# A change to a kernel

A Trainium2 kernel in raw Bass. Each change is traced through the code before it is run; then its result is given, and at the end why.

## The inputs

From the reference program:

~~~python
kernel_name = 'mk_sandwich_d1_jaxref_r4_ce00f2'
~~~

The reference program's inputs, by name, type and shape:

~~~text
L0_attn_x: float32 [8, 1024, 256]
L0_attn_norm_w: float32 [256]
L0_attn_in_proj_w: float32 [3080, 256]
L0_attn_conv_w: float32 [2560, 4]
L0_attn_conv_b: float32 [2560]
L0_attn_dt_bias: float32 [8]
L0_attn_A_log: float32 [8]
L0_attn_D_skip: float32 [8]
L0_attn_gnorm_w: float32 [512]
L0_attn_out_proj_w: float32 [256, 512]
L0_ffn_W_up: float32 [1024, 256]
L0_ffn_W_down: float32 [256, 1024]
L0_ffn_W_q: float32 [512, 256]
L0_ffn_keys: float32 [4, 64, 2, 64]
L0_ffn_down_embed: float32 [1024, 256]
L0_ffn_up_embed: float32 [1024, 256]
~~~

## The kernel

This version passes the check below. Parts that the changes do not touch are left out, as marked.

~~~python
from contextlib import ExitStack
import concourse.bass as bass
from concourse import mybir
P = 128
ALU = mybir.AluOpType
ACT = mybir.ActivationFunctionType
BF16 = mybir.dt.bfloat16
F32 = mybir.dt.float32
U32 = mybir.dt.uint32
AX_X = mybir.AxisListType.X
D = 256
DK = D // P
HEADS = 8
HD = 64
G = 128
INNER = HEADS * HD
XBC = INNER + 2 * HEADS * G
PROJ = INNER + XBC + HEADS
TAPS = 4
CHUNK = 128
CH = 2
TOK = CH * CHUNK
TILES = XBC // P
PAIRS = TILES // 2
XP, BP = INNER // TOK, HEADS // 2
FF = 1024
FT = FF // P
EXPERTS = 1024
ET = EXPERTS // P
RH = 4
KEYS = 64
XD = EXPERTS // KEYS
TOP = 8
CAND = [(0, 1, 8), (1, 1, 4), (2, 2, 2), (4, 4, 1)]
NC = sum(r * n for _, r, n in CAND)
EPS = 1e-5
MASKED = -1.0e30
FLT_MAX = 3.4028234e38
class Sig:
    def __init__(self, sem, per=1):
        self.sem, self.per = sem, per
    def at(self, group, k=0):
        return group * self.per + k + 1
def later(group):
    return not (isinstance(group, int) and group == 0)
class Steps:
    def __init__(self):
        self.n = 0
    def one(self):
        self.n += 1
        return 1
    def restart(self):
        self.n = 0
def sandwich(nc, x, in_wT, norm_w, conv_w, conv_b, dt_bias, A_log, D_skip, gnorm_w, out_wT,
             upT, downT, wq, keysT, down_eT, up_e, out):
    NG = x.shape[0] // TOK
    SEQ = 1024 // TOK
    xv = x.rearrange("(g c p) d -> g p c d", c=CH, p=P)
    ov = out.rearrange("(g c p) d -> g p c d", c=CH, p=P)
    with ExitStack() as ctx:
        def sb(name, shape, dt=F32):
            return ctx.enter_context(nc.sbuf_tensor(name, shape, dt))
        def sem(name):
            return ctx.enter_context(nc.semaphore(name))
        def sig(name, per=1):
            return Sig(sem(name), per)
# ... lines 67 to 132 left out
        DX = sb("DX", [P, INNER])
# ... lines 134 to 136 left out
        H = sb("H", [P, INNER])
        zs = sb("zs", [P, CH, INNER])
        yv = sb("yv", [P, CH, INNER])
        ssq = sb("ssq", [P, CH])
        yT = sb("yT", [P, INNER])
        v = sb("v", [P, CH, D])
        x1 = sb("x1", [P, CH, D])
        x1_late = sb("x1_late", [P, CH, D])
        h2T = sb("h2T", [P, DK, TOK])
        hid = sb("hid", [P, FT, TOK])
        sim = sb("sim", [P, CH, 2, RH, KEYS])
        s8 = sb("s8", [P, CH, 2, RH, TOP])
        i8 = sb("i8", [P, CH * RH, TOP], U32)
        i8b = sb("i8b", [P, CH * RH, TOP], BF16)
        ee = sb("ee", [P, CH * RH, XD + KEYS + 2 * TOP])
        prod = sb("prod", [P, CH * RH, NC])
        p8 = sb("p8", [P, CH * RH, TOP])
        chosen = sb("chosen", [P, CH * RH, NC])
        psel = sb("psel", [P, CH * RH, NC])
        den = sb("den", [P, CH * RH])
        rden = sb("rden", [P, CH, RH])
        cmask = sb("cmask", [P, CH * RH, TOP])
        clz = sb("clz", [P, CH, RH, NC])
        cls = sb("cls", [P, RH, NC])
        clsum = sb("clsum", [P, CH])
        last_a = sb("last_a", [P, 1])
        Em = sb("Em", [P, CH * RH, XD, KEYS])
        W = sb("W", [P, EXPERTS])
        WT = sb("WT", [P, ET, P])
# ... lines 166 to 170 left out
        banks = [ctx.enter_context(nc.psum_tensor(f"bank{i}", [P, 512], F32)) for i in range(6)]
        ring, pairb, yb, f0 = banks[0:2], banks[2:4], banks[4], banks[5]
        fA = ctx.enter_context(nc.psum_tensor("products", [P, EXPERTS], F32))
# ... lines 174 to 181 left out
        own_dve, own_act, own_pool = sem("own_dve"), sem("own_act"), sem("own_pool")
        arrived_dve, arrived_act, arrived_pool = sem("arrived_dve"), sem("arrived_act"), sem("arrived_pool")
# ... lines 184 to 195 left out
        Xdt_done, Xw_done, DX_done = sig("Xdt_done", CH), sig("Xw_done", CH), sig("DX_done", CH)
        S_ps, H_scaled, H_done, H_kept = sig("S_ps", CH), sig("H_scaled", CH), sig("H_done", CH), sig("H_kept")
        bounds_done = sig("bounds_done")
        Yn_ps, Yn_read = sig("Yn_ps", CH), sig("Yn_read", CH)
        y_done, sq_done = sig("y_done", CH), sig("sq_done", CH)
        yT_ps, yT_sb = sig("yT_ps", CH), sig("yT_sb", CH)
        rooty, out_ps, out_read = sig("rooty"), sig("out_ps", CH), sig("out_read")
        stats3, root3, stats4, root4 = sig("stats3"), sig("root3"), sig("stats4"), sig("root4")
        h2_done, h2T_ps, h2T_sb, xres_read = sig("h2_done"), sig("h2T_ps"), sig("h2T_sb"), sig("xres_read")
        sim_ps, sim_sb = sig("sim_ps", CH), sig("sim_sb", CH)
        A_ps = sig("A_ps", CH)
        up_ps, up_done = sig("up_ps", FT // 2), sig("up_done", FT // 2)
        earg_done, ee_done = sig("earg_done"), sig("ee_done")
        E_done, P_done, Zs_done = (sig(n, CH * RH) for n in ("E_done", "P_done", "Zs_done"))
        Z_done = sig("Z_done", CH * RH)
        clz_done, cls_done = sig("clz_done", CH), sig("cls_done", CH)
        W_part, W_done = sig("W_part", CH * (RH - 1)), sig("W_done", CH)
        WT_ps, WT_sb = sig("WT_ps", 2 * CH), sig("WT_sb", 2 * CH)
        out_part, f_ps, f_sb, x1_kept = sig("out_part"), sig("f_ps"), sig("f_sb"), sig("x1_kept")
        down_ps = sig("down_ps", CH)
        statsf, rootf, o_done = sig("statsf"), sig("rootf"), sig("o_done")
        block = ctx.enter_context(nc.Block())
        def bc(ap, axis, n):
            return ap.unsqueeze(axis).to_broadcast([*ap.shape[:axis], n, *ap.shape[axis:]])
        def heads3(ap):
            return ap.rearrange("p (h d) -> p h d", h=HEADS)
# ... lines 222 to 239 left out
            def rows_of(g, more):
                if later(g):
                    sp.wait_ge(xres_read.sem, xres_read.at(g - 1))
                sp.dma_start(x_res[:], xv[g]).then_inc(xres_loaded, 16)
                if more:
                    sp.wait_ge(x_read.sem, x_read.at(g))
                    sp.dma_start(x_in[:], xv[g + 1]).then_inc(x_loaded, 16)
            def store(e):
                sp.wait_ge(o_done.sem, o_done.at(e))
                sp.dma_start(ov[e], f[:]).then_inc(stored, 16)
# ... lines 250 to 260 left out
        def _(pool):
# ... lines 262 to 289 left out
            def mixer_norm(g):
                pool.wait_ge(stats1.sem, stats1.at(g))
                pool.sem_inc(arrived_pool, 1)
                nc.gpsimd.tensor_scalar(ve[:, 0:CH], mv1[:, :, 1], EPS, None, ALU.add).then_inc(own_pool, own.one())
                nc.gpsimd.tensor_scalar(ve[:, CH:], mv1[:, :, 1], 1.0 + EPS, EPS * EPS, ALU.mult, ALU.add)\
                    .then_inc(own_pool, own.one())
# ... lines 296 to 306 left out
            def mixer_halo(g):
                pool.wait_ge(halo_kept.sem, halo_kept.at(g))
                if later(g):
                    pool.wait_ge(conv_done.sem, conv_done.at(g - 1, TILES - 1))
                nc.gpsimd.tensor_tensor(halo_sum[:], halo[:], cw[:, :, 0:1].to_broadcast([P, TILES, TAPS - 1]), ALU.mult)\
                    .then_inc(own_pool, own.one())
                nc.gpsimd.tensor_tensor(halo_part[:], halo[:, :, 1:], cw[:, :, 1:2].to_broadcast([P, TILES, TAPS - 2]),
                                        ALU.mult).then_inc(own_pool, own.one())
                pool.wait_ge(own_pool, own.n)
                nc.gpsimd.tensor_tensor(halo_sum[:, :, 0:2], halo_sum[:, :, 0:2], halo_part[:], ALU.add)\
                    .then_inc(own_pool, own.one())
                pool.wait_ge(own_pool, own.n)
                nc.gpsimd.tensor_tensor(halo_part[:, :, 0:1], halo[:, :, 2:3], cw[:, :, 2:3], ALU.mult)\
                    .then_inc(own_pool, own.one())
                pool.wait_ge(own_pool, own.n)
                nc.gpsimd.tensor_tensor(halo_sum[:, :, 0:1], halo_sum[:, :, 0:1], halo_part[:, :, 0:1], ALU.add)\
                    .then_inc(halo_summed.sem, 1)
            def mixer_dt_abs(g):
                pool.wait_ge(dt_sb.sem, dt_sb.at(g))
                nc.gpsimd.tensor_tensor(dt0[:], dtp[:], bc(head_c[:, 0, :], 1, CH), ALU.add)\
                    .then_inc(own_pool, own.one())
                pool.wait_ge(own_pool, own.n)
                nc.gpsimd.tensor_scalar(dt2[:], dt0[:], 0.0, 2.0, ALU.max, ALU.mult).then_inc(own_pool, own.one())
                pool.wait_ge(own_pool, own.n)
                nc.gpsimd.tensor_tensor(dt1[:], dt2[:], dt0[:], ALU.subtract).then_inc(dt_abs.sem, 1)
            def mixer_dt(g):
                pool.wait_ge(dte_done.sem, dte_done.at(g))
                pool.sem_inc(arrived_pool, 1)
                nc.gpsimd.tensor_scalar(dt1[:], dte[:], 2.0, None, ALU.add).then_inc(own_pool, own.one())
                pool.wait_ge(own_pool, own.n)
                nc.gpsimd.tensor_tensor(dts[:], dt1[:], minus1[:], ALU.pow).then_inc(own_pool, own.one())
                pool.wait_ge(own_pool, own.n)
                nc.gpsimd.tensor_tensor(dt1[:], dts[:], dte[:], ALU.mult).then_inc(own_pool, own.one())
                pool.wait_ge(own_pool, own.n)
                nc.gpsimd.tensor_tensor(dte2[:], dt1[:], dt1[:], ALU.mult).then_inc(own_pool, own.one())
                pool.wait_ge(own_pool, own.n)
                nc.gpsimd.tensor_scalar(dta[:], dte2[:], 2.0 / 17, 2.0 / 15, ALU.mult, ALU.add)\
                    .then_inc(own_pool, own.one())
                for n in (13, 11, 9, 7, 5, 3, 1):
                    pool.wait_ge(own_pool, own.n)
                    nc.gpsimd.tensor_tensor(dta[:], dta[:], dte2[:], ALU.mult).then_inc(own_pool, own.one())
                    pool.wait_ge(own_pool, own.n)
                    nc.gpsimd.tensor_scalar(dta[:], dta[:], 2.0 / n, None, ALU.add).then_inc(own_pool, own.one())
                pool.wait_ge(own_pool, own.n)
                nc.gpsimd.tensor_tensor(dta[:], dta[:], dt1[:], ALU.mult).then_inc(own_pool, own.one())
                nc.gpsimd.tensor_scalar(dt2[:], dt2[:], 0.5, None, ALU.mult).then_inc(own_pool, own.one())
                pool.wait_ge(own_pool, own.n)
                if later(g):
                    pool.wait_ge(Xw_done.sem, Xw_done.at(g - 1, CH - 1))
                nc.gpsimd.tensor_tensor(dts[:], dta[:], dt2[:], ALU.add).then_inc(own_pool, own.one())
                pool.wait_ge(own_pool, own.n)
                if later(g):
                    pool.wait_ge(rows_ps.sem, rows_ps.at(g - 1, 2 * CH - 1))
                nc.gpsimd.tensor_tensor(da[:], dts[:], bc(neg_a[:], 1, CH), ALU.mult).then_inc(da_done.sem, 1)
            def mixer_cum(g):
                pool.wait_ge(cum_sb.sem, cum_sb.at(g))
                nc.gpsimd.tensor_tensor(cum[:, 1], cum[:, 2], cum[:, 0], ALU.subtract).then_inc(own_pool, own.one())
                if later(g):
                    pool.wait_ge(decay_done.sem, decay_done.at(g - 1, 2 * CH - 1))
                pool.wait_ge(own_pool, own.n)
                pool.sem_inc(arrived_pool, 1)
                nc.gpsimd.tensor_scalar(ncum[:], cum[:, 0], -1.0, None, ALU.mult).then_inc(cum_diff.sem, 1)
            def mixer_keep(g):
                pool.wait_ge(bounds_done.sem, bounds_done.at(g))
                if later(g):
                    pool.wait_ge(H_done.sem, H_done.at(g - 1, CH - 1))
                    pool.wait_ge(Yi_ps.sem, Yi_ps.at(g - 1, CH - 1))
                pool.sem_inc(arrived_pool, 1)
                nc.gpsimd.tensor_scalar(H[:], H[:], keep[:, 0:1], keep[:, 1:2], ALU.min, ALU.max)\
                    .then_inc(H_kept.sem, 1)
            def mixer_scale(g, c):
                pool.wait_ge(X_sb.sem, X_sb.at(g, c))
                if c or later(g):
                    pool.wait_ge(Yn_ps.sem, Yn_ps.at(g, c - 1))
                pool.wait_ge(da_done.sem, da_done.at(g))
                nc.gpsimd.tensor_tensor(heads3(Xdt[:]), heads3(Xt[:]), bc(dts[:, c, :], 2, HD), ALU.mult)\
                    .then_inc(Xdt_done.sem, 1)
                pool.wait_ge(Xdt_done.sem, Xdt_done.at(g, c))
                pool.wait_ge(ecum_done.sem, ecum_done.at(g))
                if c or later(g):
                    pool.wait_ge(S_ps.sem, S_ps.at(g, c - 1))
                nc.gpsimd.tensor_tensor(heads3(Xw[:]), heads3(Xdt[:]), bc(ecum[:, 1, c, :], 2, HD), ALU.mult)\
                    .then_inc(Xw_done.sem, 1)
            def mixer_decay(g, c):
                if c == 0:
                    pool.wait_ge(H_kept.sem, H_kept.at(g))
                else:
                    pool.wait_ge(H_done.sem, H_done.at(g, c - 1))
                pool.wait_ge(ecum_done.sem, ecum_done.at(g))
                pool.wait_ge(Yi_ps.sem, Yi_ps.at(g, c))
                nc.gpsimd.tensor_tensor(heads3(H[:]), heads3(H[:]), bc(ecum[:, 2, c, :], 2, HD), ALU.mult)\
                    .then_inc(H_scaled.sem, 1)
            def mixer_skip(g, c):
                pool.wait_ge(X_sb.sem, X_sb.at(g, c))
                if c or later(g):
                    pool.wait_ge(Yn_ps.sem, Yn_ps.at(g, c - 1))
                nc.gpsimd.tensor_tensor(DX[:].rearrange("p (h d) -> p h d", h=HEADS),
                                        Xt[:].rearrange("p (h d) -> p h d", h=HEADS),
                                        bc(head_c[:, 2, :], 2, HD), ALU.mult).then_inc(DX_done.sem, 1)
            def mixer_root_y(g):
                pool.wait_ge(sq_done.sem, sq_done.at(g, CH - 1))
                pool.sem_inc(arrived_pool, 1)
                nc.gpsimd.tensor_scalar(vey[:], ssq[:], 1.0 / INNER, EPS, ALU.mult, ALU.add)\
                    .then_inc(own_pool, own.one())
                pool.wait_ge(own_pool, own.n)
                nc.gpsimd.tensor_tensor(rsy[:], vey[:], half_neg[:, 0:CH], ALU.pow).then_inc(rooty.sem, 1)
            def tail_root(t, stats, mv, scratch, dst, done):
                pool.wait_ge(stats.sem, stats.at(t))
                pool.sem_inc(arrived_pool, 1)
                nc.gpsimd.tensor_scalar(scratch[:], mv[:, :, 1], EPS, None, ALU.add).then_inc(own_pool, own.one())
                pool.wait_ge(own_pool, own.n)
                nc.gpsimd.tensor_tensor(dst[:], scratch[:], half_neg[:, 0:CH], ALU.pow).then_inc(done.sem, 1)
            def tail_root4(t):
                pool.wait_ge(stats4.sem, stats4.at(t))
                if later(t):
                    pool.wait_ge(h2_done.sem, h2_done.at(t - 1))
                pool.sem_inc(arrived_pool, 1)
                nc.gpsimd.tensor_scalar(ve4[:], mv3[:, :, 1], EPS, None, ALU.add).then_inc(own_pool, own.one())
                nc.gpsimd.tensor_scalar(neg_mean4[:], mv3[:, :, 0], -1.0, None, ALU.mult).then_inc(own_pool, own.one())
                pool.wait_ge(own_pool, own.n)
                nc.gpsimd.tensor_tensor(rs4[:], ve4[:], half_neg[:, 0:CH], ALU.pow).then_inc(own_pool, own.one())
                pool.wait_ge(own_pool, own.n)
                nc.gpsimd.tensor_tensor(shift4[:], rs4[:], neg_mean4[:], ALU.mult).then_inc(root4.sem, 1)
            def weigh(e, c, *heads):
                for h in heads:
                    k = c * RH + h
                    if h == 0:
                        pool.wait_ge(ee_done.sem, ee_done.at(e))
                    if later(e):
                        pool.wait_ge(W_part.sem, W_part.at(e - 1, c * (RH - 1) + max(h - 1, 0)))
                    nc.gpsimd.tensor_tensor(Em[:, k], bc(ee[:, k, 0:XD], 2, KEYS),
                                            bc(ee[:, k, XD:XD + KEYS], 1, XD), ALU.mult).then_inc(E_done.sem, 1)
            def collect(e, c, *heads):
                flat = [Em[:, c * RH + h].rearrange("p a b -> p (a b)") for h in range(RH)]
                for h in heads:
                    if h == 1:
                        pool.wait_ge(Zs_done.sem, Zs_done.at(e, c * RH))
                        if c or later(e):
                            pool.wait_ge(WT_ps.sem, WT_ps.at(e, 2 * (c - 1) + 1))
                    pool.wait_ge(Zs_done.sem, Zs_done.at(e, c * RH + h))
                    if h >= 2:
                        pool.wait_ge(W_part.sem, W_part.at(e, c * (RH - 1) + h - 2))
                    nc.gpsimd.tensor_tensor(W[:], flat[0] if h == 1 else W[:], flat[h], ALU.add)\
                        .then_inc(W_part.sem, 1)
                    if h == RH - 1:
                        pool.wait_ge(cls_done.sem, cls_done.at(e, c))
                        pool.wait_ge(W_part.sem, W_part.at(e, c * (RH - 1) + RH - 2))
                        nc.gpsimd.tensor_tensor(W[:, EXPERTS - 1:], W[:, EXPERTS - 1:], clsum[:, c:c + 1], ALU.add)\
                            .then_inc(W_done.sem, 1)
            def do_group(g, e, f, n):
                a, b, c = g is not None, e is not None, f is not None
                if a:
                    mixer_dt_abs(g)
                if b:
                    tail_root4(e)
                if c:
                    collect(f, 0, 2, 3)
                if a:
                    mixer_dt(g)
                    mixer_keep(g)
                if c:
                    collect(f, 1, 1, 2, 3)
                if a:
                    mixer_cum(g)
                if b:
                    weigh(e, 0, 0, 1, 2, 3)
                if a:
                    mixer_scale(g, 0)
                    mixer_skip(g, 0)
                    mixer_decay(g, 0)
                if c:
                    tail_root(f, statsf, mvf, vf, rsf, rootf)
                if a:
                    mixer_scale(g, 1)
                    mixer_skip(g, 1)
                    mixer_decay(g, 1)
                if b:
                    weigh(e, 1, 0, 1)
                if a:
                    mixer_root_y(g)
                if n is not None:
                    mixer_norm(n)
                if b:
                    collect(e, 0, 1)
                if a:
                    tail_root(g, stats3, mv2, ve3, rs3, root3)
                if n is not None:
                    mixer_halo(n)
                if b:
                    weigh(e, 1, 2, 3)
                pool.wait_ge(own_pool, own.n)
                pool.sem_clear(own_pool)
                own.restart()
            mixer_norm(0)
            mixer_halo(0)
            do_group(0, None, None, 1)
            do_group(1, 0, None, 2)
            do_group(2, 1, 0, 3)
            with pool.Fori(3, NG - 1) as g:
                do_group(g, g - 1, g - 2, g + 1)
            do_group(NG - 1, NG - 2, NG - 3, None)
            do_group(None, NG - 1, NG - 2, None)
            do_group(None, None, NG - 1, None)
        @block.scalar
        def _(act):
            own = Steps()
            act.wait_ge(loaded_c, 16 * 9)
            nc.scalar.activation(neg_a[:], head_c[:, 1, :], ACT.Exp).then_inc(own_act, own.one())
            act.wait_ge(own_act, own.n)
            nc.scalar.mul(neg_a[:], neg_a[:], -1.0).then_inc(own_act, own.one())
# ... lines 517 to 544 left out
            def mixer_hT(g):
                act.wait_ge(hT_ps.sem, hT_ps.at(g))
                nc.scalar.activation(hT[:], yb[:].rearrange("p (k t) -> p k t", k=DK), ACT.Copy)\
                    .then_inc(hT_sb.sem, 1)
            def mixer_dt(g):
                act.wait_ge(dt_ps.sem, dt_ps.at(g))
                if later(g):
                    act.wait_ge(da_done.sem, da_done.at(g - 1))
                nc.scalar.activation(dtp[:], yb[:, 0:CH * HEADS].rearrange("p (c h) -> p c h", c=CH), ACT.Copy)\
                    .then_inc(dt_sb.sem, 1)
            def mixer_dt_exp(g):
                act.wait_ge(dt_abs.sem, dt_abs.at(g))
                nc.scalar.activation(dte[:], dt1[:], ACT.Exp, scale=-1.0).then_inc(dte_done.sem, 1)
            def silu(g, j):
                act.wait_ge(conv_done.sem, conv_done.at(g, 2 * j + 1))
                nc.scalar.activation(xbcT[:, 2 * j:2 * j + 2, :], acc[:, j % 2], ACT.Silu)\
                    .then_inc(silu_done.sem, 1)
# ... lines 562 to 577 left out
            def mixer_cum(g):
                act.wait_ge(cum_ps.sem, cum_ps.at(g))
                if later(g):
                    act.wait_ge(ecum_done.sem, ecum_done.at(g - 1))
                nc.scalar.activation(cum[:, 0:3:2],
                                     yb[:, 0:2 * CH * HEADS].rearrange("p (a c h) -> p a c h", a=2, c=CH), ACT.Copy)\
                    .then_inc(cum_sb.sem, 1)
            def mixer_exp(g):
                act.wait_ge(cum_diff.sem, cum_diff.at(g))
                if later(g):
                    act.wait_ge(H_done.sem, H_done.at(g - 1, CH - 1))
                nc.scalar.activation(ecum[:], cum[:], ACT.Exp).then_inc(ecum_done.sem, 1)
            def mixer_decay(g, c):
                for q in range(2):
                    act.wait_ge(rows_ps.sem, rows_ps.at(g, 2 * c + q))
                    k = 2 * c + q
                    if k >= 2 or later(g):
                        act.wait_ge(sL_done.sem, sL_done.at(g, k - 2))
                    for i in range(4):
                        h = 4 * q + i
                        last = nc.scalar.activation(Ldec[:, h, :], pairb[q][:, i * P:(i + 1) * P], ACT.Exp,
                                                    bias=ncum[:, c, h:h + 1])
                    last.then_inc(decay_done.sem, 1)
            def mixer_move(g, c):
                act.wait_ge(X_ps.sem, X_ps.at(g, c))
                if c or later(g):
                    act.wait_ge(Xw_done.sem, Xw_done.at(g, c - 1))
                if c or later(g):
                    act.wait_ge(DX_done.sem, DX_done.at(g, c - 1))
                nc.scalar.activation(Xt[:], ring[c][:], ACT.Copy).then_inc(X_sb.sem, 1)
            def mixer_B(g, c):
                for q in range(2):
                    act.wait_ge(Bt_ps.sem, Bt_ps.at(g, 2 * c + q))
                    if c or later(g):
                        act.wait_ge(S_ps.sem, S_ps.at(g, c - 1))
                    nc.scalar.activation(Btok[:, 4 * q:4 * q + 4, :],
                                         pairb[q][:].rearrange("p (h t) -> p h t", h=4), ACT.Copy)\
                        .then_inc(Bt_sb.sem, 1)
            def mixer_z(g, c):
                act.wait_ge(z_ps.sem, z_ps.at(g, c))
                if later(g):
                    act.wait_ge(sq_done.sem, sq_done.at(g - 1, c))
                nc.scalar.activation(zs[:, c], ring[c][:], ACT.Silu).then_inc(z_done.sem, 1)
            def mixer_square(g, c):
                act.wait_ge(y_done.sem, y_done.at(g, c))
                if c == 0 and later(g):
                    act.wait_ge(rooty.sem, rooty.at(g - 1))
                nc.scalar.activation(zs[:, c], yv[:, c], ACT.Square, accum_out=ssq[:, c:c + 1])\
                    .then_inc(sq_done.sem, 1)
            def mixer_yT(g, c):
                act.wait_ge(yT_ps.sem, yT_ps.at(g, c))
                if c or later(g):
                    act.wait_ge(out_ps.sem, out_ps.at(g, c - 1))
                nc.scalar.activation(yT[:], ring[c][:], ACT.Copy).then_inc(yT_sb.sem, 1)
            def tail_norm(t, g):
                act.wait_ge(root4.sem, root4.at(t))
                act.wait_ge(hT_ps.sem, hT_ps.at(t if g is None else g))
                for c in range(CH):
                    last = nc.scalar.activation(hn[:, c, :], x1[:, c, :], ACT.Identity, scale=rs4[:, c:c + 1],
                                                bias=shift4[:, c:c + 1])
                last.then_inc(h2_done.sem, 1)
            def tail_keep(t):
                act.wait_ge(xres_read.sem, xres_read.at(t))
                if later(t):
                    act.wait_ge(o_done.sem, o_done.at(t - 1))
                nc.scalar.activation(x1_late[:], x1[:], ACT.Copy).then_inc(x1_kept.sem, 1)
            def tail_h2T(t):
                act.wait_ge(h2T_ps.sem, h2T_ps.at(t))
                if later(t):
                    act.wait_ge(A_ps.sem, A_ps.at(t - 1, CH - 1))
                nc.scalar.activation(h2T[:], yb[:].rearrange("p (k t) -> p k t", k=DK), ACT.Copy)\
                    .then_inc(h2T_sb.sem, 1)
            def ffn_sim(e, c):
                act.wait_ge(sim_ps.sem, sim_ps.at(e, c))
                if later(e):
                    act.wait_ge(earg_done.sem, earg_done.at(e - 1))
                nc.scalar.activation(sim[:, c].rearrange("p a h k -> p (a h k)"), yb[:], ACT.Copy)\
                    .then_inc(sim_sb.sem, 1)
            def ffn_up(e, j):
                act.wait_ge(up_ps.sem, up_ps.at(e, j))
                if later(e):
                    act.wait_ge(down_ps.sem, down_ps.at(e - 1, CH - 1))
                nc.scalar.activation(hid[:, 2 * j:2 * j + 2, :], yb[:].rearrange("p (a t) -> p a t", a=2), ACT.Silu)\
                    .then_inc(up_done.sem, 1)
            def ffn_exp(e):
                act.wait_ge(earg_done.sem, earg_done.at(e))
                nc.scalar.activation(ee[:], ee[:], ACT.Exp).then_inc(ee_done.sem, 1)
            def ffn_experts(e, c, *heads):
                if 0 in heads:
                    act.wait_ge(clz_done.sem, clz_done.at(e, c))
                    if c or later(e):
                        act.wait_ge(cls_done.sem, cls_done.at(e, c - 1))
                    if later(e):
                        act.wait_ge(W_done.sem, W_done.at(e - 1, c))
                    nc.scalar.activation(cls[:], clz[:, c], ACT.Silu, accum_out=clsum[:, c:c + 1])\
                        .then_inc(cls_done.sem, 1)
                for h in heads:
                    act.wait_ge(Z_done.sem, Z_done.at(e, c * RH + h))
                    flat = Em[:, c * RH + h].rearrange("p a b -> p (a b)")
                    nc.scalar.activation(flat, flat, ACT.Silu, scale=rden[:, c, h:h + 1]).then_inc(Zs_done.sem, 1)
            def ffn_WT(e, c):
                for q in range(2):
# ... lines 680 to 687 left out
            def ffn_out(e):
                act.wait_ge(f_ps.sem, f_ps.at(e))
                if later(e):
                    act.wait_ge(stored, 16 * e)
                nc.scalar.activation(f[:], f0[:].rearrange("p (c d) -> p c d", c=CH), ACT.Copy).then_inc(f_sb.sem, 1)
            def do_group(g, e, f, n):
                a, b, c = g is not None, e is not None, f is not None
                def pairs(*js):
                    for j in js:
                        if a:
                            if j >= 2:
                                silu(g, j - 2)
                            mixer_pair(g, j)
# ... lines 701 to 721 left out
                    ffn_sim(e, 1)
                pairs(5)
                if c:
                    ffn_experts(f, 1, 1)
                pairs(6)
                if c:
                    ffn_experts(f, 1, 2, 3)
                if b:
                    ffn_up(e, 0)
                pairs(7)
                if b:
                    ffn_up(e, 1)
                    ffn_exp(e)
                if a:
                    mixer_cum(g)
                pairs(8)
                if b:
                    ffn_up(e, 2)
                pairs(9)
                if b:
                    ffn_up(e, 3)
                if a:
                    silu(g, PAIRS - 2)
                    silu(g, PAIRS - 1)
                    mixer_move(g, 0)
                if c:
                    ffn_WT(f, 1)
                if a:
                    mixer_exp(g)
                    mixer_decay(g, 0)
                if c:
                    ffn_out(f)
                if a:
                    mixer_B(g, 0)
                if a:
                    mixer_move(g, 1)
                    mixer_decay(g, 1)
                    mixer_square(g, 0)
                    mixer_B(g, 1)
                if b:
                    tail_keep(e)
                    ffn_experts(e, 0, 0, 1)
                if a:
                    mixer_yT(g, 0)
                    mixer_square(g, 1)
                    mixer_yT(g, 1)
                if b:
# ... lines 769 to 787 left out
        def _(dve):
            own = Steps()
            V = nc.vector
# ... lines 791 to 820 left out
            def mixer_conv(g, j):
# ... lines 822 to 827 left out
                V.tensor_tensor(acc[:, r, :, 0:TAPS - 1], acc[:, r, :, 0:TAPS - 1], halo_sum[:, 2 * j:2 * j + 2, :],
                                ALU.add).then_inc(own_dve, own.one())
                before = [0, 0]
                for k in range(TAPS - 1):
# ... lines 832 to 843 left out
            def mixer_scores(g, c):
                for q in range(2):
                    dve.wait_ge(sc_ps.sem, sc_ps.at(g, 2 * c + q))
                    dve.wait_ge(decay_done.sem, decay_done.at(g, 2 * c + q))
                    if c or later(g):
                        dve.wait_ge(Yn_ps.sem, Yn_ps.at(g, c - 1))
                    V.tensor_tensor(sL[:, 4 * q:4 * q + 4, :], pairb[q][:].rearrange("p (h t) -> p h t", h=4),
                                    Ldec[:, 4 * q:4 * q + 4, :], ALU.mult).then_inc(sL_done.sem, 1)
            def mixer_state(g, c):
                dve.wait_ge(Yi_ps.sem, Yi_ps.at(g, c))
                if later(g):
                    dve.wait_ge(yT_ps.sem, yT_ps.at(g - 1, c))
                    dve.wait_ge(sq_done.sem, sq_done.at(g - 1, c))
                V.tensor_tensor(heads3(yv[:, c]), heads3(ring[1 - c][:]), bc(ecum[:, 0, c, :], 2, HD), ALU.mult)\
                    .then_inc(Yi_read.sem, 1)
            def mixer_step(g, c):
                dve.wait_ge(H_scaled.sem, H_scaled.at(g, c))
                dve.wait_ge(S_ps.sem, S_ps.at(g, c))
                V.tensor_tensor(H[:], H[:], ring[c][:], ALU.add).then_inc(H_done.sem, 1)
            def mixer_gate(g, c):
                dve.wait_ge(Yi_read.sem, Yi_read.at(g, c))
                dve.wait_ge(Yn_ps.sem, Yn_ps.at(g, c))
                V.tensor_tensor(yv[:, c], yv[:, c], yb[:], ALU.add).then_inc(Yn_read.sem, 1)
                dve.wait_ge(Yn_read.sem, Yn_read.at(g, c))
                dve.wait_ge(z_done.sem, z_done.at(g, c))
                V.tensor_tensor(yv[:, c], yv[:, c], zs[:, c], ALU.mult).then_inc(y_done.sem, 1)
# ... lines 870 to 886 left out
            def tail_residual(t):
                dve.wait_ge(root3.sem, root3.at(t))
                for c in range(CH):
                    V.tensor_scalar(v[:, c, :], v[:, c, :], mv2[:, c, 0:1], rs3[:, c:c + 1],
                                    ALU.subtract, ALU.mult).then_inc(own_dve, own.one())
                dve.wait_ge(own_dve, own.n)
                dve.wait_ge(xres_loaded, 16 * (t + 1))
                if later(t):
                    dve.wait_ge(x1_kept.sem, x1_kept.at(t - 1))
                    dve.wait_ge(h2_done.sem, h2_done.at(t - 1))
                V.tensor_tensor(x1[:], v[:], x_res[:], ALU.add).then_inc(xres_read.sem, 1)
                dve.wait_ge(xres_read.sem, xres_read.at(t))
                for c in range(CH):
# ... lines 900 to 904 left out
            def ffn_best(e):
                best = []
                for c in range(CH):
                    dve.wait_ge(sim_sb.sem, sim_sb.at(e, c))
                    dve.sem_inc(arrived_dve, 1)
                    for s in range(2):
                        for h in range(RH):
                            V.max(s8[:, c, s, h, :], sim[:, c, s, h, :]).then_inc(own_dve, own.one())
                    best.append(own.n)
                for c in range(CH):
                    dve.wait_ge(own_dve, best[c])
                    for h in range(RH):
                        V.max_index(i8[:, c * RH + h, :], s8[:, c, 0, h, :], sim[:, c, 0, h, :])\
                            .then_inc(own_dve, own.one())
                    rows = ee[:, c * RH:(c + 1) * RH]
                    if c == 0 and later(e):
                        dve.wait_ge(E_done.sem, E_done.at(e - 1, CH * RH - 1))
                    V.tensor_tensor(rows[:, :, 0:XD], sim[:, c, 0, :, 0:XD], bc(s8[:, c, 0, :, 0], 2, XD),
                                    ALU.subtract).then_inc(own_dve, own.one())
                    V.tensor_tensor(rows[:, :, XD:XD + KEYS], sim[:, c, 1], bc(s8[:, c, 1, :, 0], 2, KEYS),
                                    ALU.subtract).then_inc(own_dve, own.one())
                    for s in range(2):
                        at = XD + KEYS + s * TOP
                        last = V.tensor_tensor(rows[:, :, at:at + TOP], s8[:, c, s], bc(s8[:, c, s, :, 0], 2, TOP),
                                               ALU.subtract)
                        last.then_inc(earg_done.sem if c == CH - 1 and s == 1 else own_dve,
                                      1 if c == CH - 1 and s == 1 else own.one())
                dve.wait_ge(own_dve, own.n)
                V.tensor_copy(i8b[:], i8[:]).then_inc(own_dve, own.one())
                dve.wait_ge(own_dve, own.n)
                V.tensor_scalar(cmask[:], i8b[:], float(XD), None, ALU.is_ge).then_inc(own_dve, own.one())
            def ffn_choose(e):
                dve.wait_ge(ee_done.sem, ee_done.at(e))
                top_x, top_y = ee[:, :, XD + KEYS:XD + KEYS + TOP], ee[:, :, XD + KEYS + TOP:]
                at = 0
                for first, rows, n in CAND:
                    V.tensor_tensor(prod[:, :, at:at + rows * n].rearrange("p h (r n) -> p h r n", n=n),
                                    bc(top_x[:, :, first:first + rows], 3, n), bc(top_y[:, :, 0:n], 2, rows),
                                    ALU.mult).then_inc(own_dve, own.one())
                    at += rows * n
                dve.wait_ge(own_dve, own.n)
                for k in range(CH * RH):
                    V.max(p8[:, k, :], prod[:, k, :]).then_inc(own_dve, own.one())
                dve.wait_ge(own_dve, own.n)
                V.tensor_tensor(chosen[:], prod[:], bc(p8[:, :, TOP - 1], 2, NC), ALU.is_ge)\
                    .then_inc(own_dve, own.one())
                dve.wait_ge(own_dve, own.n)
                V.tensor_tensor(psel[:], chosen[:], prod[:], ALU.mult).then_inc(own_dve, own.one())
                dve.wait_ge(own_dve, own.n)
                V.tensor_reduce(den[:], psel[:], AX_X, ALU.add).then_inc(own_dve, own.one())
                divisor = own.n
                if later(e):
                    dve.wait_ge(Zs_done.sem, Zs_done.at(e - 1, CH * RH - 1))
                masked = clz[:].rearrange("p c h k -> p (c h) k")
                at = 0
                for first, rows, n in CAND:
                    V.tensor_tensor(masked[:, :, at:at + rows * n].rearrange("p h (r n) -> p h r n", n=n),
                                    psel[:, :, at:at + rows * n].rearrange("p h (r n) -> p h r n", n=n),
                                    bc(cmask[:, :, first:first + rows], 3, n), ALU.mult).then_inc(own_dve, own.one())
                    at += rows * n
                dve.wait_ge(own_dve, divisor)
                V.reciprocal(rden[:].rearrange("p c h -> p (c h)"), den[:]).then_inc(own_dve, own.one())
            def ffn_last(e, c):
                dve.wait_ge(A_ps.sem, A_ps.at(e, c))
                V.tensor_copy(last_a[:], fA[:, EXPERTS - 1:]).then_inc(own_dve, own.one())
                dve.wait_ge(own_dve, own.n)
                V.scalar_tensor_tensor(clz[:, c], clz[:, c], last_a[:, 0:1], bc(rden[:, c], 2, NC),
                                       ALU.mult, ALU.mult).then_inc(clz_done.sem, 1)
            def ffn_mask(e, c, *heads):
                for h in heads:
                    k = c * RH + h
                    flat = Em[:, k].rearrange("p a b -> p (a b)")
                    dve.wait_ge(E_done.sem, E_done.at(e, k))
                    V.scalar_tensor_tensor(flat, flat, p8[:, k, TOP - 1:TOP], flat, ALU.is_ge, ALU.mult)\
                        .then_inc(P_done.sem, 1)
            def ffn_times(e, c, *heads):
                for h in heads:
                    k = c * RH + h
                    flat = Em[:, k].rearrange("p a b -> p (a b)")
                    dve.wait_ge(P_done.sem, P_done.at(e, k))
                    V.tensor_tensor(flat, flat, fA[:], ALU.mult).then_inc(Z_done.sem, 1)
            def ffn_stats(e):
                dve.wait_ge(f_sb.sem, f_sb.at(e))
                for c in range(CH):
                    V.bn_stats(fst[:, c, :], f[:, c, :]).then_inc(own_dve, own.one())
                dve.wait_ge(own_dve, own.n)
                for c in range(CH):
                    last = V.bn_aggr(mvf[:, c, :], fst[:, c, :])
                last.then_inc(statsf.sem, 1)
            def ffn_store(e):
                dve.wait_ge(rootf.sem, rootf.at(e))
                for c in range(CH):
                    V.tensor_scalar(f[:, c, :], f[:, c, :], mvf[:, c, 0:1], rsf[:, c:c + 1],
                                    ALU.subtract, ALU.mult).then_inc(own_dve, own.one())
                dve.wait_ge(own_dve, own.n)
                dve.wait_ge(x1_kept.sem, x1_kept.at(e))
                V.tensor_tensor(f[:], f[:], x1_late[:], ALU.add).then_inc(o_done.sem, 1)
            def do_group(g, e, f, n):
                a, b, c = g is not None, e is not None, f is not None
                def conv(*js):
                    for j in js:
                        if a:
                            mixer_conv(g, j)
# ... lines 1008 to 1088 left out
        def _(pe):
# ... lines 1090 to 1100 left out
            def mixer_hT(g):
                pe.wait_ge(hn_done.sem, hn_done.at(g))
                if later(g):
                    pe.wait_ge(Yn_read.sem, Yn_read.at(g - 1, CH - 1))
                for c in range(CH):
                    for k in range(DK):
                        last = nc.tensor.transpose(yb[:, k * TOK + c * P:k * TOK + (c + 1) * P],
                                                   hn[:, c, k * P:(k + 1) * P], ident[:])
                last.then_inc(hT_ps.sem, 1)
            def mixer_dt(g):
                pe.wait_ge(hT_sb.sem, hT_sb.at(g))
                for c in range(CH):
                    for k in range(DK):
                        last = mm(yb[:, c * HEADS:(c + 1) * HEADS], hT[:, k, c * P:(c + 1) * P],
                                  w_in[:, k, INNER + XBC:], start=k == 0, stop=k == DK - 1)
                last.then_inc(dt_ps.sem, 1)
# ... lines 1117 to 1134 left out
            def mixer_cum(g, e):
                pe.wait_ge(da_done.sem, da_done.at(g))
                if e is not None:
                    pe.wait_ge(up_done.sem, up_done.at(e, 1))
                n = CH * HEADS
                mm(yb[:, 0:n], tri[:], da[:].rearrange("p c h -> p (c h)"), start=True, stop=True)
                mm(yb[:, n:2 * n], ones[:], da[:].rearrange("p c h -> p (c h)"), start=True, stop=True)\
                    .then_inc(cum_ps.sem, 1)
            def mixer_z(g, c):
                pe.wait_ge(conv_done.sem, conv_done.at(g, 2 * (2 + c) + 1))
                for k in range(DK):
                    last = mm(ring[c][:], hT[:, k, c * P:(c + 1) * P], w_in[:, k, 0:INNER],
                              start=k == 0, stop=k == DK - 1)
                last.then_inc(z_ps.sem, 1)
# ... lines 1149 to 1170 left out
            def mixer_B(g, c):
                pe.wait_ge(silu_done.sem, silu_done.at(g, XP + BP - 1))
                for q in range(2):
                    pe.wait_ge(decay_done.sem, decay_done.at(g, 2 * c + q))
                    for i in range(4):
                        last = nc.tensor.transpose(pairb[q][:, i * P:(i + 1) * P],
                                                   xbcT[:, INNER // P + 4 * q + i, c * P:(c + 1) * P], ident[:])
                    last.then_inc(Bt_ps.sem, 1)
# ... lines 1179 to 1190 left out
            def mixer_scores(g, c):
                for q in range(2):
                    pe.wait_ge(Bt_sb.sem, Bt_sb.at(g, 2 * c + q))
                    for i in range(4):
                        h = 4 * q + i
                        last = mm(pairb[q][:, i * P:(i + 1) * P], xbcT[:, INNER // P + h, c * P:(c + 1) * P],
                                  xbcT[:, INNER // P + HEADS + h, c * P:(c + 1) * P], start=True, stop=True)
                    last.then_inc(sc_ps.sem, 1)
            def mixer_S(g, c):
                pe.wait_ge(Xw_done.sem, Xw_done.at(g, c))
                pe.wait_ge(X_sb.sem, X_sb.at(g, c))
                for h in range(HEADS):
                    last = mm(ring[c][:, h * HD:(h + 1) * HD], Btok[:, h, :], Xw[:, h * HD:(h + 1) * HD],
                              start=True, stop=True)
                last.then_inc(S_ps.sem, 1)
# ... lines 1206 to 1230 left out
            def mixer_out(g, c):
                pe.wait_ge(folded, 2)
                pe.wait_ge(yT_sb.sem, yT_sb.at(g, c))
                for i in range(INNER // P):
                    last = mm(ring[0][:, c * D:(c + 1) * D], yT[:, i * P:(i + 1) * P], w_out[:, i, :],
                              start=i == 0, stop=i == INNER // P - 1)
                last.then_inc(out_ps.sem, 1)
# ... lines 1238 to 1248 left out
            def ffn_sim(e, c):
                if c == 0:
                    pe.wait_ge(h2T_sb.sem, h2T_sb.at(e))
                else:
                    pe.wait_ge(sim_sb.sem, sim_sb.at(e, 0))
                for k in range(DK):
                    last = mm(yb[:], h2T[:, k, c * P:(c + 1) * P], w_sim[:, k, :], start=k == 0, stop=k == DK - 1)
                last.then_inc(sim_ps.sem, 1)
# ... lines 1257 to 1265 left out
            def ffn_up(e, j, g=None):
                if j == 0:
                    pe.wait_ge(sim_sb.sem, sim_sb.at(e, 1))
                elif g is not None:
                    pe.wait_ge(cum_sb.sem, cum_sb.at(g))
                else:
                    pe.wait_ge(up_done.sem, up_done.at(e, j - 1))
                for a in range(2):
                    for k in range(DK):
                        last = mm(yb[:, a * TOK:(a + 1) * TOK], w_up[:, k, (2 * j + a) * P:(2 * j + a + 1) * P],
                                  h2T[:, k, :], start=k == 0, stop=k == DK - 1)
                last.then_inc(up_ps.sem, 1)
# ... lines 1278 to 1298 left out
            def ffn_out(e, c):
                for q in range(2):
                    pe.wait_ge(WT_sb.sem, WT_sb.at(e, 2 * c + q))
                    for i in range(4):
                        last = mm(f0[:, c * D:(c + 1) * D], WT[:, 4 * q + i, :], w_ue[:, 4 * q + i, :], start=False,
                                  stop=c == CH - 1 and q == 1 and i == 3)
                last.then_inc(out_part.sem if c == 0 else f_ps.sem, 1)
            def do_group(g, e, f, n):
                a, b, c = g is not None, e is not None, f is not None
                def pairs(*js):
                    for j in js:
                        if a:
                            mixer_pair(g, j)
# ... lines 1312 to 1392 left out
    def tiles(wT):
        return np.ascontiguousarray(wT.reshape(-1, P, wT.shape[1]).transpose(1, 0, 2))
    def every(a):
        return np.ascontiguousarray(np.broadcast_to(a, (P, a.shape[0])))
# ... lines 1397 to 1415 left out
def kernel(**inputs):
# ... lines 1417 to 1421 left out
    args = {n: nc.dram_tensor(f"{n}_dram", a.shape, mybir.dt.from_np(a.dtype), kind="ExternalInput").ap()
            for n, a in arrays.items()}
    out = nc.dram_tensor("out_dram", arrays["x"].shape, F32, kind="ExternalOutput").ap()
# ... lines 1425 to 1429 left out
~~~

## The check

Each version is built for the chip and then run in the instruction-level simulator with its race detector on. The run must end, and the outputs must be finite and agree with the reference within bounds. A version can fail by a data race, a semaphore race, a deadlock, NaN or inf, wrong values, a read of memory that it has not written, or a refusal by the build. The simulator fills memory that was never written with NaN and refuses most reads of bytes that still belong to an earlier tile.

## Change 1, to the kernel above

~~~diff
--- before.py
+++ after.py
@@ -148,7 +148,8 @@
         s8 = sb("s8", [P, CH, 2, RH, TOP])
         i8 = sb("i8", [P, CH * RH, TOP], U32)
         i8b = sb("i8b", [P, CH * RH, TOP], BF16)
-        ee = sb("ee", [P, CH * RH, XD + KEYS + 2 * TOP])
+        cand = sb("cand", [P, CH * RH, NC])
+        top = sb("top", [P, CH * RH])
         prod = sb("prod", [P, CH * RH, NC])
         p8 = sb("p8", [P, CH * RH, TOP])
         chosen = sb("chosen", [P, CH * RH, NC])
@@ -205,7 +206,9 @@
         sim_ps, sim_sb = sig("sim_ps", CH), sig("sim_sb", CH)
         A_ps = sig("A_ps", CH)
         up_ps, up_done = sig("up_ps", FT // 2), sig("up_done", FT // 2)
-        earg_done, ee_done = sig("earg_done"), sig("ee_done")
+        top_done, prod_done = sig("top_done"), sig("prod_done")
+        sims_read = sig("sims_read", CH)
+        S_done = sig("S_done", CH * RH)
         E_done, P_done, Zs_done = (sig(n, CH * RH) for n in ("E_done", "P_done", "Zs_done"))
         Z_done = sig("Z_done", CH * RH)
         clz_done, cls_done = sig("clz_done", CH), sig("cls_done", CH)
@@ -431,11 +434,11 @@
                 for h in heads:
                     k = c * RH + h
                     if h == 0:
-                        pool.wait_ge(ee_done.sem, ee_done.at(e))
+                        pool.wait_ge(sim_sb.sem, sim_sb.at(e, c))
                     if later(e):
                         pool.wait_ge(W_part.sem, W_part.at(e - 1, c * (RH - 1) + max(h - 1, 0)))
-                    nc.gpsimd.tensor_tensor(Em[:, k], bc(ee[:, k, 0:XD], 2, KEYS),
-                                            bc(ee[:, k, XD:XD + KEYS], 1, XD), ALU.mult).then_inc(E_done.sem, 1)
+                    nc.gpsimd.tensor_tensor(Em[:, k], bc(sim[:, c, 0, h, 0:XD], 2, KEYS),
+                                            bc(sim[:, c, 1, h], 1, XD), ALU.add).then_inc(S_done.sem, 1)
             def collect(e, c, *heads):
                 flat = [Em[:, c * RH + h].rearrange("p a b -> p (a b)") for h in range(RH)]
                 for h in heads:
@@ -464,12 +467,14 @@
                 if a:
                     mixer_dt(g)
                     mixer_keep(g)
+                if b:
+                    weigh(e, 0, 0, 1, 2, 3)
                 if c:
                     collect(f, 1, 1, 2, 3)
+                if b:
+                    weigh(e, 1, 0, 1, 2, 3)
                 if a:
                     mixer_cum(g)
-                if b:
-                    weigh(e, 0, 0, 1, 2, 3)
                 if a:
                     mixer_scale(g, 0)
                     mixer_skip(g, 0)
@@ -480,8 +485,6 @@
                     mixer_scale(g, 1)
                     mixer_skip(g, 1)
                     mixer_decay(g, 1)
-                if b:
-                    weigh(e, 1, 0, 1)
                 if a:
                     mixer_root_y(g)
                 if n is not None:
@@ -492,8 +495,6 @@
                     tail_root(g, stats3, mv2, ve3, rs3, root3)
                 if n is not None:
                     mixer_halo(n)
-                if b:
-                    weigh(e, 1, 2, 3)
                 pool.wait_ge(own_pool, own.n)
                 pool.sem_clear(own_pool)
                 own.restart()
@@ -650,7 +651,8 @@
             def ffn_sim(e, c):
                 act.wait_ge(sim_ps.sem, sim_ps.at(e, c))
                 if later(e):
-                    act.wait_ge(earg_done.sem, earg_done.at(e - 1))
+                    act.wait_ge(sims_read.sem, sims_read.at(e - 1, c))
+                    act.wait_ge(S_done.sem, S_done.at(e - 1, c * RH + RH - 1))
                 nc.scalar.activation(sim[:, c].rearrange("p a h k -> p (a h k)"), yb[:], ACT.Copy)\
                     .then_inc(sim_sb.sem, 1)
             def ffn_up(e, j):
@@ -659,9 +661,15 @@
                     act.wait_ge(down_ps.sem, down_ps.at(e - 1, CH - 1))
                 nc.scalar.activation(hid[:, 2 * j:2 * j + 2, :], yb[:].rearrange("p (a t) -> p a t", a=2), ACT.Silu)\
                     .then_inc(up_done.sem, 1)
-            def ffn_exp(e):
-                act.wait_ge(earg_done.sem, earg_done.at(e))
-                nc.scalar.activation(ee[:], ee[:], ACT.Exp).then_inc(ee_done.sem, 1)
+            def ffn_exp(e, k):
+                if k == 0:
+                    act.wait_ge(top_done.sem, top_done.at(e))
+                    for i in range(CH * RH):
+                        last = nc.scalar.activation(prod[:, i], cand[:, i], ACT.Exp, bias=top[:, i:i + 1])
+                    last.then_inc(prod_done.sem, 1)
+                act.wait_ge(S_done.sem, S_done.at(e, k))
+                flat = Em[:, k].rearrange("p a b -> p (a b)")
+                nc.scalar.activation(flat, flat, ACT.Exp, bias=top[:, k:k + 1]).then_inc(E_done.sem, 1)
             def ffn_experts(e, c, *heads):
                 if 0 in heads:
                     act.wait_ge(clz_done.sem, clz_done.at(e, c))
@@ -731,7 +739,8 @@
                 pairs(7)
                 if b:
                     ffn_up(e, 1)
-                    ffn_exp(e)
+                    for k in range(RH):
+                        ffn_exp(e, k)
                 if a:
                     mixer_cum(g)
                 pairs(8)
@@ -753,6 +762,9 @@
                     ffn_out(f)
                 if a:
                     mixer_B(g, 0)
+                if b:
+                    for k in range(RH, CH * RH):
+                        ffn_exp(e, k)
                 if a:
                     mixer_move(g, 1)
                     mixer_decay(g, 1)
@@ -914,35 +926,27 @@
                 for c in range(CH):
                     dve.wait_ge(own_dve, best[c])
                     for h in range(RH):
-                        V.max_index(i8[:, c * RH + h, :], s8[:, c, 0, h, :], sim[:, c, 0, h, :])\
-                            .then_inc(own_dve, own.one())
-                    rows = ee[:, c * RH:(c + 1) * RH]
-                    if c == 0 and later(e):
-                        dve.wait_ge(E_done.sem, E_done.at(e - 1, CH * RH - 1))
-                    V.tensor_tensor(rows[:, :, 0:XD], sim[:, c, 0, :, 0:XD], bc(s8[:, c, 0, :, 0], 2, XD),
-                                    ALU.subtract).then_inc(own_dve, own.one())
-                    V.tensor_tensor(rows[:, :, XD:XD + KEYS], sim[:, c, 1], bc(s8[:, c, 1, :, 0], 2, KEYS),
-                                    ALU.subtract).then_inc(own_dve, own.one())
-                    for s in range(2):
-                        at = XD + KEYS + s * TOP
-                        last = V.tensor_tensor(rows[:, :, at:at + TOP], s8[:, c, s], bc(s8[:, c, s, :, 0], 2, TOP),
-                                               ALU.subtract)
-                        last.then_inc(earg_done.sem if c == CH - 1 and s == 1 else own_dve,
-                                      1 if c == CH - 1 and s == 1 else own.one())
+                        last = V.max_index(i8[:, c * RH + h, :], s8[:, c, 0, h, :], sim[:, c, 0, h, :])
+                        last.then_inc(own_dve, own.one()) if h < RH - 1 else last.then_inc(sims_read.sem, 1)
+                    at = 0
+                    for first, rows, n in CAND:
+                        V.tensor_tensor(cand[:, c * RH:(c + 1) * RH, at:at + rows * n]
+                                        .rearrange("p h (r n) -> p h r n", n=n),
+                                        bc(s8[:, c, 0, :, first:first + rows], 3, n),
+                                        bc(s8[:, c, 1, :, 0:n], 2, rows), ALU.add).then_inc(own_dve, own.one())
+                        at += rows * n
+                dve.wait_ge(own_dve, own.n)
+                if later(e):
+                    dve.wait_ge(E_done.sem, E_done.at(e - 1, CH * RH - 1))
+                V.tensor_scalar(top[:], cand[:, :, 0], -1.0, None, ALU.mult).then_inc(top_done.sem, 1)
+                dve.wait_ge(sims_read.sem, sims_read.at(e, CH - 1))
                 dve.wait_ge(own_dve, own.n)
                 V.tensor_copy(i8b[:], i8[:]).then_inc(own_dve, own.one())
                 dve.wait_ge(own_dve, own.n)
                 V.tensor_scalar(cmask[:], i8b[:], float(XD), None, ALU.is_ge).then_inc(own_dve, own.one())
             def ffn_choose(e):
-                dve.wait_ge(ee_done.sem, ee_done.at(e))
-                top_x, top_y = ee[:, :, XD + KEYS:XD + KEYS + TOP], ee[:, :, XD + KEYS + TOP:]
-                at = 0
-                for first, rows, n in CAND:
-                    V.tensor_tensor(prod[:, :, at:at + rows * n].rearrange("p h (r n) -> p h r n", n=n),
-                                    bc(top_x[:, :, first:first + rows], 3, n), bc(top_y[:, :, 0:n], 2, rows),
-                                    ALU.mult).then_inc(own_dve, own.one())
-                    at += rows * n
-                dve.wait_ge(own_dve, own.n)
+                dve.wait_ge(prod_done.sem, prod_done.at(e))
+                dve.sem_inc(arrived_dve, 1)
                 for k in range(CH * RH):
                     V.max(p8[:, k, :], prod[:, k, :]).then_inc(own_dve, own.one())
                 dve.wait_ge(own_dve, own.n)
~~~

### Trace

1. The diff in order.
 - SBUF: `ee` goes (8·96·4 = 3072 B per partition). `cand` [P, 8, 20] and `top` [P, 8] come in (672 B).
 - Signals: `earg_done` and `ee_done` go. `top_done`, `prod_done`, `sims_read` (per 2) and `S_done` (per 8) come in.
 - Pool `weigh`: reads `sim`, adds, increments `S_done`.
 - Pool `do_group`: `weigh(e, 0, all)` moves before `collect(f, 1, ...)`, and `weigh(e, 1, all)` sits right after it. Both precede `mixer_cum(g)`.
 - ACT `ffn_sim`: waits on `sims_read` and `S_done` of e-1.
 - ACT `ffn_exp(e, k)`: writes `prod` from `cand`, then `Em[:, k]` in place. k 0..3 run before `mixer_cum`, and k 4..7 after `mixer_B(g, 0)`.
 - DVE `ffn_best`: fills `cand` and `top`. DVE `ffn_choose`: takes `prod` from ACT and adds an `arrived_dve` increment.

2. Space and names. SBUF shrinks by 2400 B. Net semaphores grow by two; the hidden declarations prevent a full count against the 256 on the core, of which some are reserved. Printed uses of `ee`, `ee_done` and `earg_done` are all replaced.

3. Shapes. `NC` = 8+4+4+4 = 20. In `cand`, the out slice for (1, 1, 8-wide first entry) is [P, 4, 1, 8]. `s8[:, c, 0, :, 0:1]` broadcast on axis 3 and `s8[:, c, 1, :, 0:8]` on axis 2 give the same shape. For (4, 4, 1) all three are [P, 4, 4, 1]. The label in that first case is corrected: the entry is (0, 1, 8). In `weigh`, `sim[:, c, 0, h, 0:XD]` [P, 16] becomes [P, 16, 64], and `sim[:, c, 1, h]` [P, 64] becomes [P, 16, 64]. All operands are SBUF fp32, so Pool may read them. `bias=top[:, k:k+1]` is a [P, 1] pointer, legal for ACT.

4. Does `weigh` read `sim` after its write? For h == 0 it waits for `sim_sb.at(e, c)`: 2e+1 for c=0, 2e+2 for c=1. Both calls start with head 0, so each half is covered, and later heads follow on the same queue.

5. Is `sim[:, c]` overwritten too early? Its readers are `V.max`, `V.max_index` and Pool. The maxes are waited with `dve.wait_ge(own_dve, best[c])` before the indices. `sims_read` is incremented on the h=3 index of each c, so its value 2(e-1)+c+1 follows all four: the Trainium skill's PSUM page makes the VectorE queue strict FIFO. Pool's reads are covered by `S_done.at(e - 1, c * RH + RH - 1)`, which is 8(e-1)+4 or 8(e-1)+8. Each head adds one, so the count needs every head. Closed for e = 1, for a middle trip and for the last.

6. `Em` reuse. The new sum overwrites `Em[:, k]` after the previous `collect` read it. `weigh(e, 0)` waits for `W_part` indices 0, 0, 1, 2 of e-1. Index 0 comes from `collect(e, 0, 1)` in the previous group, and 1 and 2 from `collect(f, 0, 2, 3)` above it. `weigh(e, 1)` waits for 3, 3, 4, 5, supplied by `collect(f, 1, 1, 2, 3)` directly above. Had `weigh(e, 1)` stood before that collect, Pool would block itself; it does not. Heads 0 and 1 are both read by the first collect, which index 0 or 3 covers.

7. In-place exponent. ACT waits for `S_done.at(e, k)` before rewriting `Em[:, k]`, and DVE's mask waits for `E_done.at(e, k)`, now incremented by ACT. `E_done` has one producer, in order k = 0..7. No other increment meets the waits.

8. `top` and `cand` reuse. Rewriting `top` follows `E_done.at(e - 1, 7)`, which ends every bias read. `cand` is rewritten before that wait. Is ACT still reading the old `cand`? The candidate exponents end with `prod_done`, and `ffn_choose(e-1)` waits for it on DVE. DVE's `do_group` is left out, but ACT's `ffn_experts(e, 0, 0, 1)` in the same group needs `clz_done`, whose producer uses the `rden` that `ffn_choose` makes. So choose(e-1) lies in the earlier group, before `ffn_best(e)`. Closed.

9. `prod` reuse. ACT writes it after `top_done(e)`. DVE's earlier reads of `prod` (max, `chosen`, `psel`) are each followed by `dve.wait_ge(own_dve, own.n)` in choose(e-1), before the DVE signals `top_done(e)`. `last.then_inc` on the eighth activation covers the first seven, as ACT is strict FIFO too.

10. DVE reads inside `ffn_best`. The `cand` adds follow the `best[c]` wait. `top` follows `wait_ge(own_dve, own.n)`, which includes all eight adds. The copy of `i8` needs the h=3 indices, which left `own_dve`; `sims_read.at(e, CH - 1)` = 2e+2 brings them back. The remaining six are in `own.n`.

11. Does the order make a cycle? ACT reaches `ffn_exp(e, 0..3)` before `mixer_cum(g)`. It needs `top_done(e)`, formerly the place of `earg_done(e)`, and `S_done(e, 3)`. Pool before that does `mixer_dt_abs`, `tail_root4`, `collect(f, 0, 2, 3)`, `mixer_dt`, `mixer_keep`, then weigh. `collect(f, 0, ...)` needs `Zs_done(f, 2..3)`, and `Zs_done` is counted in order, so ACT issues them before the printed `ffn_experts(f, 1, 1)`. `mixer_dt` completion was already needed by `cum_ps`. `sim_sb(e, 0)` precedes the printed `ffn_sim(e, 1)`. `prod_done` is signalled before the first `S_done` wait of `ffn_exp`, so choose cannot be held by Pool's `weigh(e, ...)`.

12. New dependence: ACT now waits for Pool past `mixer_keep(g)`, which needs `bounds_done(g)` from DVE. The DVE place of that increment is left out. A cycle would need it to sit behind something needing ACT after `ffn_exp`; no printed line shows this.

13. `ffn_exp(e, 4..7)` needs Pool past `collect(f, 1, ...)` and `weigh(e, 1)`. Those need `Zs_done(f, 7)` from ACT's earlier `ffn_experts(f, 1, 2, 3)`, `cls_done(f, 1)`, `WT_ps(f, 1)` and `sim_sb(e, 1)`, none behind this ACT point. Pool formerly did that collect before `mixer_cum`, which ACT's `mixer_exp` already needed. For the DVE mask of c=1, the old producer stood after `mixer_decay(g, 1)`; the new one comes earlier in the dependence order, before `mixer_move(g, 1)`. In the tail groups `a` is false and the order stays the same.

14. Values. Formerly exp(x-mx)·exp(y-my); now exp(x+y-(mx+my)). The mask compares `Em` with `p8[7]`. Both are exp of the same fp32 sum with the same bias: Pool and DVE each round one fp32 add, and ACT applies the same bias operation to both. So a selected element meets its threshold exactly. `cand[:, :, 0]` is the largest pair, so exponents are at most 0: no overflow, and `den` includes 1.

15. `arrived_dve` is only incremented in printed lines, as in `ffn_best`. Its neighbours are a cross-engine wait and `V.max`, the same sequence as there.

16. Weighing. The riskiest new access is the `cand` rewrite before the `E_done` wait, closed by `dve.wait_ge(prod_done.sem, prod_done.at(e))` in the previous group. The remaining doubt is the unseen position of `bounds_done`. The forecast is a pass.

Verdict before the run: it passes the check (chance of passing: 82 in 100).

### Result

The version passed the check. It also gave the right result on a Trainium2 chip.

## Why change 1 passed

A near version deadlocked:

~~~text
DeadlockException: Deadlock detected!
simulate(): machine quiescent with 45 timeline(s) still parked — deadlock:
  core 0 I-1388: parked on SemWait { wait: SyncWait { sync_type: semaphore, id: 185, ant_name: Some("S_done"), wait_mode: sem_ge_imm, wait_value: Some(1), wait_reg: None }, receive_overhead_ns: 8 }
  core 0 I-2916: parked on SemWait { wait: SyncWait { sync_type: semaphore, id: 135, ant_name: Some("halo_taken"), wait_mode: sem_ge_imm, wait_value: Some(19), wait_reg: None }, receive_overhead_ns: 11 }
[cut]
~~~

From that version to this one:

~~~diff
--- before.py
+++ after.py
@@ -468,10 +468,12 @@
                     mixer_dt(g)
                     mixer_keep(g)
+                if b:
+                    weigh(e, 0, 0, 1, 2, 3)
                 if c:
                     collect(f, 1, 1, 2, 3)
+                if b:
+                    weigh(e, 1, 0, 1, 2, 3)
                 if a:
                     mixer_cum(g)
-                if b:
-                    weigh(e, 0, 0, 1, 2, 3)
                 if a:
                     mixer_scale(g, 0)
@@ -484,6 +486,4 @@
                     mixer_skip(g, 1)
                     mixer_decay(g, 1)
-                if b:
-                    weigh(e, 1, 0, 1)
                 if a:
                     mixer_root_y(g)
@@ -496,6 +496,4 @@
                 if n is not None:
                     mixer_halo(n)
-                if b:
-                    weigh(e, 1, 2, 3)
                 pool.wait_ge(own_pool, own.n)
                 pool.sem_clear(own_pool)
~~~

The easiest place to break was the queue order between Pool and ACT. On ACT, `ffn_exp(e, 0..3)` stands before `mixer_cum(g)` and waits for `S_done`. On Pool, `S_done` comes from `weigh`.

In the near version `weigh(e, 0, 0, 1, 2, 3)` stood after Pool's `mixer_cum(g)`, which opens with `pool.wait_ge(cum_sb.sem, cum_sb.at(g))`. ACT's `mixer_cum(g)` raises `cum_sb`, but it is queued behind the exponent. ACT therefore waits for Pool and Pool for ACT. The first such group is `do_group(1, 0, None, 2)`. There `S_done.at(0, 0)` is 1, which is the message's wait on `S_done` with value 1. The parked `halo_taken` wait is likely a consequence; its lines are not printed.

This version puts `weigh(e, 0, 0, 1, 2, 3)` before Pool's `mixer_cum(g)`.

The second half has the same shape. ACT runs `ffn_exp` 4 to 7 before `mixer_move(g, 1)`, while Pool's `mixer_scale(g, 1)` waits for that move's `X_sb`. A `weigh(e, 1, 0, 1)` behind it would likely close another cycle (not run separately).

`weigh(e, 1, ...)` must also follow `collect(f, 1, 1, 2, 3)`, whose `W_part` increments it awaits once `later(e)` holds, and it does. The deciding rule comes from the code: each queue issues its waits in order.

The trace in hindsight. The forecast was right. Steps 11 and 13 decided it: they walk Pool's queue up to each `weigh` and find nothing that needs ACT past `ffn_exp`. Neither says that `weigh` ahead of Pool's `mixer_cum(g)` is what breaks the `cum_sb` cycle.

Step 16 misplaces the risk: "The riskiest new access is the `cand` rewrite". The riskiest point was ACT's `S_done` wait, where the near version stopped.

The recounted numbers hold: 3072 B, 672 B, 2400 B, `NC` 20, and `W_part` indices 0, 0, 1, 2 and 3, 3, 4, 5. Step 12 rested on the left-out place of `bounds_done`, and step 8 on DVE order inferred from `clz_done`. The pass settles the doubt over `bounds_done` for this build.

To carry over. When a change makes one engine wait for another at a new place in its queue, list every wait ahead of the producer on the other queue and check that none is met by an instruction behind the new wait, starting with the first group where both parts run.
